# Normalisation adapter kernel: new row buffers, bias-add order and inverse standard deviation for the last two sequences

A Trainium2 kernel in raw Bass, reviewed for correctness before it was run.

## The reference

~~~python
import numpy as np
import jax
import jax.numpy as jnp
def _softmax(x, axis=-1):
    return jax.nn.softmax(x, axis=axis)
def _gelu(x):
    return jax.nn.gelu(x, approximate=True)
def _silu(x):
    return jax.nn.silu(x)
def _sigmoid(x):
    return jax.nn.sigmoid(x)
def _layernorm(x, axis=-1, eps=1e-05):
    m = jnp.mean(x, axis=axis, keepdims=True)
    v = jnp.var(x, axis=axis, keepdims=True)
    return (x - m) / jnp.sqrt(v + eps)
def _scatter_add(tgt, idx, src, axis=0):
    return tgt.at[idx].add(src)
def _segment_sum(src, seg, n):
    return jax.ops.segment_sum(src, seg, n)
kernel_name = 'mk_cond_seq_d1_seqx_r2_f2cc4d'
def setup_inputs(seed: int=0):
    np.random.seed(seed)
    _w = jnp.asarray
    def _rec_inputs():
        import jax
        import jax.numpy as jnp
        _rk = jax.random.key(seed)
        x = -1.528e-05 + 0.9999 * jax.random.normal(jax.random.fold_in(_rk, 1), (128, 128, 1024), jnp.float32)
        _lenS = 128 - jax.random.randint(jax.random.fold_in(_rk, 7), (128,), 0, max(1, 128 // 4) + 1, jnp.int32)
        _lenS2 = 128 - jax.random.randint(jax.random.fold_in(_rk, 8), (128,), 0, max(1, 128 // 4) + 1, jnp.int32)
        itok_B_1_2 = jax.random.randint(jax.random.fold_in(_rk, 11), (128,), 1, 3, jnp.int32)
        return (x, itok_B_1_2)
    x, itok_B_1_2 = _rec_inputs()
    def _L0_cond_setup():
        import jax, jax.numpy as jnp
        import numpy as np
        H = 1024
        K = 512
        R = 3
        B = 8
        S = 1024
        LN_EPS = 1e-05
        key = jax.random.key(seed)
        ks = jax.random.split(key, 8)
        sd_d = 1.0 / np.sqrt(H)
        sd_u = 1.0 / np.sqrt(K)
        return {'role': jax.random.randint(ks[0], (B,), 0, R), 'hidden_states': jax.random.normal(ks[1], (B, S, H), dtype=jnp.float32), 'W_down': jax.random.uniform(ks[2], (R, H, K), jnp.float32, -sd_d, sd_d), 'b_down': jax.random.uniform(ks[3], (R, K), jnp.float32, -sd_d, sd_d), 'W_up': jax.random.uniform(ks[4], (R, K, H), jnp.float32, -sd_u, sd_u), 'b_up': jax.random.uniform(ks[5], (R, H), jnp.float32, -sd_u, sd_u), 'gamma': jnp.ones((R, H), jnp.float32), 'beta': jnp.zeros((R, H), jnp.float32)}
    _L0_cond_all = _L0_cond_setup()
    _L0_cond_in = {k: v for k, v in _L0_cond_all.items() if k in ('W_down', 'b_down', 'W_up', 'b_up', 'gamma', 'beta')}
    del _L0_cond_all
    return {'x': x, 'itok_B_1_2': itok_B_1_2, 'L0_cond_W_down': _L0_cond_in['W_down'], 'L0_cond_b_down': _L0_cond_in['b_down'], 'L0_cond_W_up': _L0_cond_in['W_up'], 'L0_cond_b_up': _L0_cond_in['b_up'], 'L0_cond_gamma': _L0_cond_in['gamma'], 'L0_cond_beta': _L0_cond_in['beta']}
def reference(x, itok_B_1_2, L0_cond_W_down, L0_cond_b_down, L0_cond_W_up, L0_cond_b_up, L0_cond_gamma, L0_cond_beta):
    import jax
    import jax.numpy as jnp
    def _L0_cond_ref(role, hidden_states, W_down, b_down, W_up, b_up, gamma, beta):
        import jax, jax.numpy as jnp
        import numpy as np
        H = 1024
        K = 512
        R = 3
        B = 8
        S = 1024
        LN_EPS = 1e-05
        h = jnp.einsum('bsh,bhk->bsk', hidden_states, W_down[role]) + b_down[role][:, None, :]
        h = jax.nn.gelu(h, approximate=False)
        u = jnp.einsum('bsk,bkh->bsh', h, W_up[role]) + b_up[role][:, None, :]
        y = hidden_states + u
        mean = jnp.mean(y, axis=-1, keepdims=True)
        var = jnp.mean(jnp.square(y - mean), axis=-1, keepdims=True)
        yn = (y - mean) * jax.lax.rsqrt(var + LN_EPS)
        return yn * gamma[role][:, None, :] + beta[role][:, None, :]
    x = _L0_cond_ref(itok_B_1_2, x, L0_cond_W_down, L0_cond_b_down, L0_cond_W_up, L0_cond_b_up, L0_cond_gamma, L0_cond_beta)
    return x
_drawn_inputs = setup_inputs
def setup_inputs(seed=0):
    import zlib
    import numpy as np
    out = dict(_drawn_inputs(seed))
    spreads = {'L0_cond_gamma': (1.0, 0.2), 'L0_cond_beta': (0.0, 0.1)}
    factors = {'L0_cond_b_down': 8.0}
    for name, (base, spread) in spreads.items():
        noise = np.random.default_rng([zlib.crc32(name.encode()), seed]).standard_normal(out[name].shape)
        drawn = base * np.exp(spread * noise) if base else spread * noise
        out[name] = jnp.asarray(drawn.astype(out[name].dtype))
    for name, factor in factors.items():
        out[name] = (out[name] * factor).astype(out[name].dtype)
    return out
~~~

## The kernel before

This version passed the check below.

~~~python
from contextlib import ExitStack
import concourse.bass as bass
from concourse import mybir
F32 = mybir.dt.float32
F32R = mybir.dt.float32r
I32 = mybir.dt.int32
ALU = mybir.AluOpType
ACT = mybir.ActivationFunctionType
P = 128
BLK = 32
NQ = P // BLK
LN_EPS = 1e-05
NEWTON = 3
RSQRT_SEED = 0x5F3759DF - (1 << 22) - (1 << 30)
def adapter_kernel(nc, x, role, W_down, b_down, W_up, b_up, gamma, beta, out):
    B, T, H = x.shape
    R, _, K = W_down.shape
    FC, PC = H, H // 2
    assert T == P and B <= P and B % 4 == 0 and B >= 16 and R == 3
    HC = H // P
    KC = K // P
    QH = H // NQ
    QK = K // NQ
    NH = H // 512
    DN = HC * K // PC
    UN = KC * H // PC
    FD = HC * K // FC
    FU = KC * H // FC
    EARLY = FD // 2
    LATE = FD + FU // 2
    HEAD = 8
    RING = 4
    with ExitStack() as ctx:
        def sb(name, shape, dt=F32):
            return ctx.enter_context(nc.sbuf_tensor(name, shape, dt))
        def psum(name, cols):
            return ctx.enter_context(nc.psum_tensor(name, [P, cols], F32))
        def sem(name):
            return ctx.enter_context(nc.semaphore(name))
        wd_hi = sb("wd_hi", [P, 2 * HC * K], F32R)
        wd_lo = sb("wd_lo", [P, 2 * HC * K], F32R)
        wu_hi = sb("wu_hi", [P, 2 * KC * H], F32R)
        wu_lo = sb("wu_lo", [P, 2 * KC * H], F32R)
        BD, BU, GAMMA, BETA, PARAMS = 0, K, K + H, K + 2 * H, K + 3 * H
        params = sb("params", [P, 2 * PARAMS])
        x_quad = [sb(f"x_quad{i}", [P, NQ, QH]) for i in range(2)]
        xT_raw = sb("xT_raw", [P, HC, T])
        xT_hi = sb("xT_hi", [P, HC, T], F32R)
        xT_lo = sb("xT_lo", [P, HC, T], F32R)
        h = sb("h", [P, K])
        h_dram = nc.dram_tensor("h_dram", [P, K], F32, kind="Internal").ap()
        h_quad = sb("h_quad", [P, NQ, QK])
        hT_hi = sb("hT_hi", [P, KC, T], F32R)
        hT_lo = sb("hT_lo", [P, KC, T], F32R)
        row = [sb(f"row{i}", [P, H]) for i in range(RING)]
        w_raw = [sb(f"w_raw{i}", [P, PC]) for i in range(2)]
        ysum = sb("ysum", [P, 2])
        neg_mean = sb("neg_mean", [P, 2])
        sqsum = sb("sqsum", [P, 2])
        neg_half_var = sb("neg_half_var", [P, 2])
        rstd = [sb(f"rstd{n}", [P, 2]) for n in range(NEWTON + 1)]
        rstd_sq = sb("rstd_sq", [P, 2])
        factor = sb("factor", [P, 2])
        last_sum = sb("last_sum", [P, NH])
        NUMBER, WEIGHTS_AT, PARAMS_AT, WHEN_SPLIT, WHEN_LOADED, ROWS = range(6)
        table = sb("table", [1, ROWS * B + 1], I32)
        role_col = sb("role_col", [P, 1], I32)
        iota_col = sb("iota_col", [P, 1], I32)
        rank = sb("rank", [P, 1])
        key_col = sb("key_col", [P, 1])
        n_first_col = sb("n_first_col", [P, 1])
        opener = sb("opener", [P, 3])
        step_col = sb("step_col", [P, 1])
        slot_col = sb("slot_col", [P, 1])
        order_cols = sb("order_cols", [P, ROWS])
        scratch = x_quad[1][:, :, :].rearrange("p g f -> p (g f)")
        role_row, iota_row, key_row, cmp_row, onehot = (scratch[:, n * P:n * P + B] for n in range(5))
        role_row, iota_row = role_row.bitcast(I32), iota_row.bitcast(I32)
        p_down = psum("p_down", K)
        p_hT = psum("p_hT", KC * T)
        p_up = [psum(f"p_up{i}", H) for i in range(2)]
        p_sq = psum("p_sq", H)
        roles_loaded, iotas_ready = sem("roles_loaded"), sem("iotas_ready")
        sort_step, order_ready = sem("sort_step"), sem("order_ready")
        order_in_psum, table_ready = sem("order_in_psum"), sem("table_ready")
        first_raw = [sem(f"first_raw{i}") for i in range(RING)]
        first_hi, first_split = sem("first_hi"), sem("first_split")
        pool_raw = [sem(f"pool_raw{i}") for i in range(2)]
        pool_hi, pieces_split = sem("pool_hi"), sem("pieces_split")
        bias_loaded, params_loaded, slot_free = sem("bias_loaded"), sem("params_loaded"), sem("slot_free")
        quad_loaded = [sem(f"quad_loaded{i}") for i in range(2)]
        row_loaded = [sem(f"row_loaded{i}") for i in range(RING)]
        stored = [sem(f"stored{i}") for i in range(RING)]
        x_transposed, x_hi_ready, x_lo_ready = sem("x_transposed"), sem("x_hi_ready"), sem("x_lo_ready")
        down_done, biased, gelu_done = sem("down_done"), sem("biased"), sem("gelu_done")
        h_stored, h_quad_loaded = sem("h_stored"), sem("h_quad_loaded")
        h_transposed, h_hi_ready, h_lo_ready = sem("h_transposed"), sem("h_hi_ready"), sem("h_lo_ready")
        up_done, x_plus_bias, y_ready, mean_ready = sem("up_done"), sem("x_plus_bias"), sem("y_ready"), sem("mean_ready")
        squared, scaled, out_ready = sem("squared"), sem("scaled"), sem("out_ready")
        last_half_up, last_step, last_out = sem("last_half_up"), sem("last_step"), sem("last_out")
        half_var_ready = sem("half_var_ready")
        rstd_ready = [sem(f"rstd_ready{n}") for n in range(NEWTON + 1)]
        square_ready = [sem(f"square_ready{n}") for n in range(NEWTON)]
        factor_ready = [sem(f"factor_ready{n}") for n in range(NEWTON)]
        def seq(i, k, d):
            return i + k + d, 8 * i + 16 * ((k + d) // 2), (k + d) % 2
        def turn(i, k, d):
            return 4 * i + 16 * ((k + d) // RING), (k + d) % RING
        def live(b):
            return not isinstance(b, int) or 0 <= b < B
        def late(b, least):
            return not isinstance(b, int) or b >= least
        def is_last(b):
            return isinstance(b, int) and b == B - 1
        def is_step(i, k, n):
            return isinstance(i, int) and i + k == n
        def turned(i, k):
            b = i + k - 2
            return b + 1 if isinstance(b, int) and b >= B - 2 else b
        def split_h(b):
            if isinstance(b, int) and b >= B - 2:
                c = (b - B + 2) * KC
                return xT_hi[:, c:c + KC, :], xT_lo[:, c:c + KC, :]
            return hT_hi[:, :, :], hT_lo[:, :, :]
        def flat(t):
            return t.rearrange("p c t -> p (c t)")
        def pipeline(eng, body, first, last):
            for i in range(first, HEAD):
                body(i - i % RING, i % RING)
            with eng.Fori(HEAD, B - RING, RING) as i:
                for k in range(RING):
                    body(i, k)
            for i in range(B - RING, last + 1):
                body(i - i % RING, i % RING)
        def look_up(eng, line, b, least, most):
            at = line * B + b
            src = table[0:1, at:at + 1] if isinstance(b, int) else table[0:1, bass.ds(at, 1)]
            return eng.value_load(src, min_val=least, max_val=most)
        def cols(t, start, size):
            return t[:, start:start + size] if isinstance(start, int) else t[:, bass.ds(start, size)]
        wd_view = W_down.rearrange("r (q c a) k -> r q a c k", q=NQ, a=BLK)
        wu_view = W_up.rearrange("r (q c a) h -> r q a c h", q=NQ, a=BLK)
        h_view = h_dram.rearrange("(g t) (q f) -> q t g f", g=NQ, q=NQ)
        x_view = x.rearrange("b (g t) (q f) -> b q t g f", g=NQ, q=NQ)
        block = ctx.enter_context(nc.Block())
        @block.sync
        def _(sp):
            sp.dma_start(role_row[0:B, :], role.partition_broadcast(B)).then_inc(roles_loaded, 16)
            sp.dma_start(role_col[0:B, :], role.rearrange("(b o) -> b o", o=1)).then_inc(roles_loaded, 16)
            def load_first(n):
                buf = row[n % RING]
                if n >= RING:
                    sp.wait_ge(first_split, n - RING + 1)
                for q in range(NQ):
                    if n < FD:
                        w = FC // K
                        dst = buf[BLK * q:BLK * q + BLK, 0:FC].rearrange("p (c k) -> p c k", c=w)
                        sp.dma_start(dst, wd_view[R - 1, q, :, n * w:n * w + w, :]).then_inc(first_raw[n % RING], 16)
                    else:
                        sp.dma_start(buf[BLK * q:BLK * q + BLK, 0:FC], wu_view[R - 1, q, :, n - FD, :]).then_inc(
                            first_raw[n % RING], 16)
            for n in range(EARLY):
                load_first(n)
            sp.wait_ge(table_ready, 1)
            def load_row(b, ring16, ring):
                n = look_up(sp, NUMBER, b, 0, B - 1)
                if late(b, RING):
                    sp.wait_ge(stored[ring], ring16)
                else:
                    sp.wait_ge(first_split, FD + FU - RING + ring + 1)
                sp.dma_start(row[ring][:, :], x[bass.ds(n, 1), :, :].rearrange("o t h -> (o t) h")).then_inc(
                    row_loaded[ring], 16)
            def body(i, k):
                b, _, par = seq(i, k, 2)
                if live(b):
                    n = look_up(sp, NUMBER, b, 0, B - 1)
                    if late(b, 2):
                        sp.wait_ge(x_transposed, b - 1)
                    elif b == 1:
                        sp.wait_ge(table_ready, 2)
                    for q in range(NQ):
                        src = x_view[bass.ds(n, 1), q].rearrange("o t g f -> (o t) g f")
                        sp.dma_start(x_quad[par][BLK * q:BLK * q + BLK, :, :], src).then_inc(quad_loaded[par], 16)
                if isinstance(i, int) and i + k < 0:
                    for n in (range(EARLY, LATE), range(LATE, FD + FU))[i + k + 2]:
                        load_first(n)
                b, _, _ = seq(i, k, -1)
                if live(b):
                    sp.wait_ge(h_stored, 16 * b + 16)
                    if late(b, 1):
                        sp.wait_ge(h_transposed, b)
                    for q in range(NQ):
                        sp.dma_start(h_quad[BLK * q:BLK * q + BLK, :, :], h_view[q]).then_inc(h_quad_loaded, 16)
                b, _, _ = seq(i, k, -4)
                if live(b):
                    ring = turn(i, k, -4)[1]
                    n = look_up(sp, NUMBER, b, 0, B - 1)
                    if is_last(b):
                        for half in range(NH):
                            at = slice(half * 512, half * 512 + 512)
                            sp.wait_ge(last_out, half + 1)
                            sp.dma_start(out[bass.ds(n, 1), :, at].rearrange("o t h -> (o t) h"),
                                         row[ring][:, at]).then_inc(stored[ring], 16)
                    else:
                        sp.wait_ge(out_ready, b + 2)
                        sp.dma_start(out[bass.ds(n, 1), :, :].rearrange("o t h -> (o t) h"), row[ring][:, :]).then_inc(
                            stored[ring], 16)
                b, _, _ = seq(i, k, -1)
                if live(b) and not is_last(b):
                    load_row(b, *turn(i, k, -1))
                b, _, _ = seq(i, k, 0)
                if live(b):
                    if late(b, 1):
                        sp.wait_ge(h_quad_loaded, 16 * NQ * b)
                    sp.wait_ge(gelu_done, b + 1)
                    sp.dma_start(h_dram[:, :], h[:, :]).then_inc(h_stored, 16)
                if is_last(b):
                    load_row(b, 16 * (b // RING), b % RING)
            body(-2, 0)
            pipeline(sp, body, -1, B + 3)
            for ring in range(RING):
                sp.wait_ge(stored[ring], 16 * (B // RING) + (16 * (NH - 1) if ring == (B - 1) % RING else 0))
        @block.gpsimd
        def _(pool):
            pool.iota(iota_row[0:B, :], [[1, B]], base=0, channel_multiplier=0).then_inc(iotas_ready, 1)
            pool.iota(iota_col[:, :], [[0, 1]], base=0, channel_multiplier=1).then_inc(iotas_ready, 1)
            pool.memset(opener[:, 0:2], 0.0).then_inc(pieces_split, 1)
            def load_bias(step):
                at = step % 2 * PARAMS + BD
                pool.dma_start(params[:, at:at + K], b_down[R - 1 - step].partition_broadcast(P)).then_inc(bias_loaded, 16)
            def load_params(step):
                for at, src in ((BU, b_up), (GAMMA, gamma), (BETA, beta)):
                    at += step % 2 * PARAMS
                    pool.dma_start(params[:, at:at + H], src[R - 1 - step].partition_broadcast(P)).then_inc(params_loaded, 16)
            load_bias(0)
            pool.wait_ge(first_split, FD)
            load_params(0)
            pool.wait_ge(first_split, FD + FU)
            pool.wait_ge(table_ready, 2)
            n_first = pool.value_load(table[0:1, ROWS * B:ROWS * B + 1], min_val=0, max_val=B)
            def split_piece(par, raw_count, count, hi, lo, start):
                pool.wait_ge(pool_raw[par], raw_count)
                pool.tensor_copy(cols(hi, start, PC), w_raw[par][:, :]).then_inc(pool_hi, 1)
                pool.wait_ge(pool_hi, count)
                pool.tensor_tensor(cols(lo, start, PC), w_raw[par][:, :], cols(hi, start, PC).bitcast(F32),
                                   ALU.subtract).then_inc(pieces_split, 1)
            for step in range(1, R):
                r, slot = R - 1 - step, step % 2
                pool.wait_ge(bias_loaded, 16 * step)
                pool.wait_ge(params_loaded, 48 * step)
                if step == 2:
                    pool.wait_ge(first_split, FD + FU)
                    pool.wait_ge(up_done, n_first + 1)
                    pool.wait_ge(out_ready, n_first + 1)
                    pool.tensor_tensor(opener[:, 0:1], opener[:, 0:1], opener[:, 1:2], ALU.add).then_inc(slot_free, 1)
                    pool.wait_ge(slot_free, 1)
                load_bias(step)
                load_params(step)
                raw0 = (step - 1) * (DN // 2 + UN // 2) * 64
                done = (step - 1) * (DN + UN)
                with pool.Fori(0, DN // 2) as m:
                    for par in range(2):
                        for q in range(NQ):
                            src = wd_view[r, q, :, bass.ds(2 * m + par, 1), :].rearrange("a c k -> a (c k)")
                            pool.dma_start(w_raw[par][BLK * q:BLK * q + BLK, :], src).then_inc(pool_raw[par], 16)
                    for par in range(2):
                        split_piece(par, raw0 + 64 * m + 64, done + 2 * m + par + 1, wd_hi, wd_lo,
                                    slot * HC * K + 2 * PC * m + PC * par)
                    pool.wait_ge(pieces_split, done + 2 * m + 3)
                raw0 += DN // 2 * 64
                done += DN
                with pool.Fori(0, UN // 2) as m:
                    for par in range(2):
                        for q in range(NQ):
                            src = wu_view[r, q, :, bass.ds(m, 1), PC * par:PC * par + PC].rearrange("a c h -> a (c h)")
                            pool.dma_start(w_raw[par][BLK * q:BLK * q + BLK, :], src).then_inc(pool_raw[par], 16)
                    for par in range(2):
                        split_piece(par, raw0 + 64 * m + 64, done + 2 * m + par + 1, wu_hi, wu_lo,
                                    slot * KC * H + 2 * PC * m + PC * par)
                    pool.wait_ge(pieces_split, done + 2 * m + 3)
        def first_piece(n):
            buf = row[n % RING][:, 0:FC]
            count = 16 * NQ * (n // RING + 1)
            if n < FD:
                return buf, wd_hi[:, n * FC:n * FC + FC], wd_lo[:, n * FC:n * FC + FC], count
            m = n - FD
            return buf, wu_hi[:, m * FC:m * FC + FC], wu_lo[:, m * FC:m * FC + FC], count
        @block.scalar
        def _(act):
            act.wait_ge(pieces_split, 1)
            act.activation(factor[:, 0:1], opener[:, 0:1], ACT.Gelu)
            def round_first(n):
                buf, hi, lo, count = first_piece(n)
                act.wait_ge(first_raw[n % RING], count)
                act.activation(hi, buf, ACT.Copy).then_inc(first_hi, 1)
            for n in range(EARLY):
                round_first(n)
            act.wait_ge(x_transposed, 1)
            act.activation(xT_hi[:, :, :], xT_raw[:, :, :], ACT.Copy).then_inc(x_hi_ready, 1)
            for n in range(EARLY, LATE):
                round_first(n)
            def round_h(b):
                act.wait_ge(h_transposed, b + 1)
                if isinstance(b, int) and b >= B - 2:
                    act.wait_ge(down_done, B)
                elif late(b, 1):
                    act.wait_ge(up_done, b + 1)
                act.activation(flat(split_h(b)[0]), p_hT[:, :], ACT.Copy).then_inc(h_hi_ready, 1)
            def body(i, k):
                b = turned(i, k)
                if live(b):
                    round_h(b)
                b, _, par = seq(i, k, -3)
                if live(b):
                    act.wait_ge(mean_ready, b + 1)
                    act.activation(p_sq[:, :], row[turn(i, k, -3)[1]][:, :], ACT.Square, bias=neg_mean[:, par:par + 1],
                                   accum_out=sqsum[:, par:par + 1]).then_inc(squared, 1)
                b, _, par = seq(i, k, 1)
                if live(b):
                    act.wait_ge(x_transposed, b + 1)
                    act.wait_ge(down_done, b)
                    act.activation(xT_hi[:, :, :], xT_raw[:, :, :], ACT.Copy).then_inc(x_hi_ready, 1)
                b, _, par = seq(i, k, 0)
                if live(b):
                    act.wait_ge(biased, b + 1)
                    act.activation(h[:, :], h[:, :], ACT.Gelu).then_inc(gelu_done, 1)
                if is_step(i, k, B - 1):
                    round_h(B - 2)
                if isinstance(i, int) and i + k == 0:
                    for n in range(LATE, FD + FU):
                        round_first(n)
                b, _, par = seq(i, k, -3)
                if live(b):
                    one = slice(par, par + 1)
                    v = neg_half_var[:, one]
                    act.wait_ge(squared, b + 1)
                    act.activation(v, sqsum[:, one], ACT.Copy, scale=-0.5 / H, bias=-0.5 * LN_EPS).then_inc(half_var_ready, 1)
                    act.wait_ge(half_var_ready, b + 1)
                    act.activation(rstd[0][:, one].bitcast(I32), v.bitcast(I32), ACT.Copy, scale=-0.5,
                                   bias=float(RSQRT_SEED)).then_inc(rstd_ready[0], 1)
                    for n in range(NEWTON):
                        r = rstd[n][:, one]
                        act.wait_ge(rstd_ready[n], b + 1)
                        act.activation(rstd_sq[:, one], r, ACT.Square).then_inc(square_ready[n], 1)
                        act.wait_ge(square_ready[n], b + 1)
                        act.activation(factor[:, one], rstd_sq[:, one], ACT.Copy, scale=v, bias=1.5).then_inc(factor_ready[n], 1)
                        act.wait_ge(factor_ready[n], b + 1)
                        act.activation(rstd[n + 1][:, one], r, ACT.Copy, scale=factor[:, one]).then_inc(rstd_ready[n + 1], 1)
            pipeline(act, body, 0, B + 2)
        @block.vector
        def _(dve):
            steps = [0]
            def chain(*group):
                for ins in group:
                    ins.then_inc(sort_step, 1)
                steps[0] += len(group)
                dve.wait_ge(sort_step, steps[0])
            dve.wait_ge(roles_loaded, 32)
            dve.wait_ge(iotas_ready, 2)
            chain(dve.tensor_scalar(key_row[0:B, :], role_row[0:B, :], 0, R - 1, ALU.max, ALU.min),
                  dve.tensor_scalar(key_col[0:B, :], role_col[0:B, :], 0, R - 1, ALU.max, ALU.min))
            chain(dve.tensor_scalar(cmp_row[0:B, :], key_row[0:B, :], float(R - 1), None, ALU.is_equal, ALU.add,
                                    accum_out=n_first_col[0:B, :]),
                  dve.tensor_scalar(step_col[0:B, :], key_col[0:B, :], -1.0, float(R - 1), ALU.mult, ALU.add))
            chain(dve.scalar_tensor_tensor(key_row[0:B, :], key_row[0:B, :], -float(B), iota_row[0:B, :], ALU.mult, ALU.add),
                  dve.scalar_tensor_tensor(key_col[0:B, :], key_col[0:B, :], -float(B), iota_col[0:B, :], ALU.mult, ALU.add),
                  dve.tensor_scalar(slot_col[0:B, :], step_col[0:B, :], -1.0, 2.0, ALU.mult, ALU.add))
            chain(dve.tensor_scalar(cmp_row[0:B, :], key_row[0:B, :], key_col[0:B, :], None, ALU.is_lt, ALU.add,
                                    accum_out=rank[0:B, :]),
                  dve.tensor_tensor(slot_col[0:B, :], step_col[0:B, :], slot_col[0:B, :], ALU.mult))
            dve.tensor_copy(order_cols[0:B, NUMBER:NUMBER + 1], iota_col[0:B, :])
            for line, col, scale, offset in ((WEIGHTS_AT, slot_col, HC * K, 0), (PARAMS_AT, slot_col, PARAMS, 0),
                                            (WHEN_SPLIT, step_col, DN + UN, 1), (WHEN_LOADED, step_col, 16, 16)):
                dve.tensor_scalar(order_cols[0:B, line:line + 1], col[0:B, :], float(scale), float(offset), ALU.mult, ALU.add)
            dve.tensor_scalar(onehot[0:B, :], iota_row[0:B, :], rank[0:B, :], None, ALU.is_equal).then_inc(order_ready, 1)
            chain(dve.tensor_copy(table[0:1, ROWS * B:ROWS * B + 1], n_first_col[0:1, :]))
            dve.wait_ge(order_in_psum, 1)
            dve.tensor_copy(table[0:1, 0:B], p_up[1][0:1, 0:B]).then_inc(table_ready, 1)
            dve.wait_ge(order_in_psum, 2)
            dve.tensor_copy(table[0:1, B:ROWS * B], p_up[0][0:1, 0:(ROWS - 1) * B]).then_inc(table_ready, 1)
            dve.memset(opener[:, 2:3], 0.0).then_inc(out_ready, 1)
            def split_first(n):
                buf, hi, lo, _ = first_piece(n)
                dve.wait_ge(first_hi, n + 1)
                dve.tensor_tensor(lo, buf, hi.bitcast(F32), ALU.subtract).then_inc(first_split, 1)
            def transpose_x(i, k):
                b, half16, par = seq(i, k, 0)
                dve.wait_ge(quad_loaded[par], NQ * half16 + 16 * NQ)
                if late(b, 1):
                    dve.wait_ge(x_lo_ready, b)
                dve.transpose(xT_raw[:, :, :].rearrange("p c (g t) -> p g c t", g=NQ),
                              x_quad[par][:, :, :].rearrange("p g (c a) -> p g c a", a=BLK)).then_inc(x_transposed, 1)
            def split_x(b):
                dve.wait_ge(x_hi_ready, b + 1)
                dve.tensor_tensor(xT_lo[:, :, :], xT_raw[:, :, :], xT_hi[:, :, :].bitcast(F32),
                                  ALU.subtract).then_inc(x_lo_ready, 1)
            for n in range(EARLY):
                split_first(n)
            transpose_x(0, 0)
            split_x(0)
            for n in range(EARLY, LATE):
                split_first(n)
            def transpose_h(b):
                dve.wait_ge(h_quad_loaded, 16 * NQ * b + 16 * NQ)
                if late(b, 1):
                    dve.wait_ge(h_lo_ready, b)
                dve.transpose(p_hT[:, :].rearrange("p (c g t) -> p g c t", c=KC, g=NQ),
                              h_quad[:, :, :].rearrange("p g (c a) -> p g c a", a=BLK)).then_inc(h_transposed, 1)
            def subtract_h(b):
                hi, lo = split_h(b)
                dve.wait_ge(h_hi_ready, b + 1)
                dve.tensor_tensor(flat(lo), p_hT[:, :], flat(hi).bitcast(F32), ALU.subtract).then_inc(h_lo_ready, 1)
            def add_bias(b, ring16, ring, at):
                dve.wait_ge(row_loaded[ring], ring16 + 16)
                dve.tensor_tensor(row[ring][:, :], row[ring][:, :], cols(params, at + BU, H),
                                  ALU.add).then_inc(x_plus_bias, 1)
            def body(i, k):
                at = {}
                for d in (-4, -3, -2, 0):
                    b = seq(i, k, d)[0]
                    if live(b):
                        at[d] = look_up(dve, PARAMS_AT, b, 0, PARAMS)
                b = seq(i, k, 0)[0]
                if live(b):
                    when_loaded = look_up(dve, WHEN_LOADED, b, 16, 16 * R)
                b, _, par = seq(i, k, -3)
                if live(b):
                    y = row[turn(i, k, -3)[1]]
                    dve.wait_ge(up_done, b + 2)
                    dve.wait_ge(x_plus_bias, b + 1)
                    dve.scalar_tensor_tensor(y[:, :], p_up[par][:, :], 1.0, y[:, :], ALU.mult, ALU.add,
                                             accum_out=ysum[:, par:par + 1]).then_inc(y_ready, 1)
                    dve.wait_ge(y_ready, b + 1)
                    dve.tensor_scalar(neg_mean[:, par:par + 1], ysum[:, par:par + 1], -1.0 / H, None,
                                      ALU.mult).then_inc(mean_ready, 1)
                b = turned(i, k)
                if live(b):
                    transpose_h(b)
                b, _, par = seq(i, k, -4)
                if live(b):
                    y = row[turn(i, k, -4)[1]]
                    dve.wait_ge(scaled, b + 1)
                    dve.wait_ge(rstd_ready[NEWTON], b + 1)
                    dve.scalar_tensor_tensor(y[:, :], y[:, :], rstd[NEWTON][:, par:par + 1],
                                             cols(params, at[-4] + BETA, H), ALU.mult, ALU.add).then_inc(out_ready, 1)
                b = turned(i, k)
                if live(b):
                    subtract_h(b)
                if live(seq(i, k, 1)[0]):
                    transpose_x(i, k + 1)
                b = seq(i, k, 0)[0]
                if live(b):
                    dve.wait_ge(bias_loaded, when_loaded)
                    if late(b, 1):
                        dve.wait_ge(params_loaded, 3 * when_loaded)
                        dve.wait_ge(h_stored, 16 * b)
                    dve.wait_ge(down_done, b + 1)
                    dve.tensor_tensor(h[:, :], p_down[:, :], cols(params, at[0] + BD, K), ALU.add).then_inc(biased, 1)
                if is_step(i, k, B - 1):
                    transpose_h(B - 2)
                b = seq(i, k, -2)[0]
                if live(b) and not (isinstance(b, int) and b >= B - 2):
                    if not late(b, 1):
                        dve.wait_ge(params_loaded, 3 * look_up(dve, WHEN_LOADED, b, 16, 16 * R))
                    add_bias(b, *turn(i, k, -2), at[-2])
                if is_step(i, k, B - 1):
                    subtract_h(B - 2)
                if live(seq(i, k, 1)[0]):
                    split_x(seq(i, k, 1)[0])
                if isinstance(i, int) and i + k == 0:
                    for n in range(LATE, FD + FU):
                        split_first(n)
                b, _, par = seq(i, k, -3)
                if live(b):
                    y = row[turn(i, k, -3)[1]]
                    dve.wait_ge(squared, b + 1)
                    dve.scalar_tensor_tensor(y[:, :], y[:, :], neg_mean[:, par:par + 1],
                                             cols(params, at[-3] + GAMMA, H), ALU.add, ALU.mult).then_inc(scaled, 1)
                if is_step(i, k, B - 1) or is_step(i, k, B):
                    b = turned(i, k) + (1 if is_step(i, k, B - 1) else 0)
                    add_bias(b, 16 * (b // RING), b % RING, look_up(dve, PARAMS_AT, b, 0, PARAMS))
            pipeline(dve, body, 0, B + 1)
            b, par, ring = B - 1, (B - 1) % 2, (B - 1) % RING
            at_before, at_last = (look_up(dve, PARAMS_AT, n, 0, PARAMS) for n in (b - 1, b))
            y = row[ring]
            dve.wait_ge(x_plus_bias, b + 1)
            dve.wait_ge(last_half_up, 1)
            dve.scalar_tensor_tensor(y[:, 0:512], p_up[par][:, 0:512], 1.0, y[:, 0:512], ALU.mult, ALU.add,
                                     accum_out=last_sum[:, 0:1]).then_inc(last_step, 1)
            dve.wait_ge(up_done, b + 2)
            dve.scalar_tensor_tensor(y[:, 512:H], p_up[par][:, 512:H], 1.0, y[:, 512:H], ALU.mult, ALU.add,
                                     accum_out=last_sum[:, 1:2]).then_inc(last_step, 1)
            dve.wait_ge(last_step, 2)
            dve.tensor_scalar(neg_mean[:, par:par + 1], last_sum[:, 0:1], last_sum[:, 1:2], -1.0 / H, ALU.add,
                              ALU.mult).then_inc(mean_ready, 1)
            before = row[(b - 1) % RING]
            dve.wait_ge(scaled, b)
            dve.wait_ge(rstd_ready[NEWTON], b)
            dve.scalar_tensor_tensor(before[:, :], before[:, :], rstd[NEWTON][:, 1 - par:2 - par],
                                     cols(params, at_before + BETA, H), ALU.mult, ALU.add).then_inc(out_ready, 1)
            dve.wait_ge(squared, b + 1)
            dve.scalar_tensor_tensor(y[:, :], y[:, :], neg_mean[:, par:par + 1], cols(params, at_last + GAMMA, H),
                                     ALU.add, ALU.mult).then_inc(scaled, 1)
            dve.wait_ge(scaled, b + 1)
            dve.wait_ge(rstd_ready[NEWTON], b + 1)
            for half in range(NH):
                part = y[:, half * 512:half * 512 + 512]
                dve.scalar_tensor_tensor(part, part, rstd[NEWTON][:, par:par + 1], cols(params, at_last + BETA + half * 512, 512),
                                         ALU.mult, ALU.add).then_inc(last_out, 1)
        @block.tensor
        def _(pe):
            pe.wait_ge(order_ready, 1)
            pe.matmul(p_up[1][0:1, 0:B], order_cols[0:B, NUMBER:NUMBER + 1], onehot[0:B, :], start=True,
                      stop=True).then_inc(order_in_psum, 1)
            for n in range(ROWS - 1):
                mm = pe.matmul(p_up[0][0:1, n * B:n * B + B], order_cols[0:B, n + 1:n + 2], onehot[0:B, :], start=True, stop=True)
                if n == 0:
                    mm.then_inc(up_done, 1)
            mm.then_inc(order_in_psum, 1)
            pe.wait_ge(table_ready, 2)
            def product(dst, a_hi, a_lo, w_hi, w_lo, first, last):
                pe.matmul(dst, a_hi, w_hi, start=first, stop=False)
                pe.matmul(dst, a_hi, w_lo, start=False, stop=False)
                return pe.matmul(dst, a_lo, w_hi, start=False, stop=last)
            def body(i, k):
                at = {}
                for d in (-2, 0):
                    b = seq(i, k, d)[0]
                    if live(b):
                        at[d] = look_up(pe, WEIGHTS_AT, b, 0, HC * K)
                b = seq(i, k, 0)[0]
                if live(b):
                    when_split = look_up(pe, WHEN_SPLIT, b, 1, (R - 1) * (DN + UN) + 1)
                b, _, _ = seq(i, k, 0)
                if live(b):
                    pe.wait_ge(pieces_split, when_split)
                    pe.wait_ge(x_lo_ready, b + 1)
                    for c in range(HC):
                        if isinstance(b, int) and b == 0 and c % (FC // K) == 0:
                            pe.wait_ge(first_split, c // (FC // K) + 1)
                        mm = product(p_down[:, :], xT_hi[:, c, :], xT_lo[:, c, :], cols(wd_hi, at[0] + c * K, K),
                                     cols(wd_lo, at[0] + c * K, K), c == 0, c == HC - 1)
                    mm.then_inc(down_done, 1)
                b, _, par = seq(i, k, -2)
                if live(b):
                    if isinstance(b, int) and b == 0:
                        pe.wait_ge(first_split, FD + FU)
                    pe.wait_ge(h_lo_ready, b + 1)
                    if late(b, 2):
                        pe.wait_ge(y_ready, b - 1)
                    hi, lo = split_h(b)
                    for n in range(NH):
                        for c in range(KC):
                            off = at[-2] + c * H + n * 512
                            mm = product(p_up[par][:, n * 512:n * 512 + 512], hi[:, c, :], lo[:, c, :],
                                         cols(wu_hi, off, 512), cols(wu_lo, off, 512), c == 0, c == KC - 1)
                        if is_last(b) and n == 0:
                            mm.then_inc(last_half_up, 1)
                    mm.then_inc(up_done, 1)
            pipeline(pe, body, 0, B + 1)
_INS = ["x", "itok_B_1_2", "L0_cond_W_down", "L0_cond_b_down", "L0_cond_W_up", "L0_cond_b_up", "L0_cond_gamma", "L0_cond_beta"]
def kernel(**inputs):
    import numpy as _np
    import concourse.bacc as _bacc
    from concourse import mybir as _mybir
    from concourse.bass_utils import run_bass_kernel_spmd as _run
    nc = _bacc.Bacc("TRN2", target_bir_lowering=False, num_devices=1)
    arrays, args = {}, []
    for name in _INS:
        a = _np.ascontiguousarray(inputs[name])
        arrays[f"in_{name}"] = a
        args.append(nc.dram_tensor(f"in_{name}", a.shape, _mybir.dt.from_np(a.dtype), kind="ExternalInput").ap())
    out = nc.dram_tensor("out", inputs["x"].shape, _mybir.dt.float32, kind="ExternalOutput").ap()
    adapter_kernel(nc, *args, out)
    return _run(nc, [arrays], core_ids=[0]).results[0]["out"]
~~~

## The change

The change shortens the tail of the pipeline. The last two sequences no longer wait for a free ring row: once their transposes are done, `x_quad[0]` and `x_quad[1]` are idle, so the plain rows are loaded there earlier and the up-bias is added earlier. The very last sequence replaces the three-step Newton chain on the Scalar engine with a square root, whose table is fetched ahead by a dummy call, followed by a Vector reciprocal and one Newton step. Its final scale and shift run in halves, so the first half can be stored while the second is computed.

~~~diff
--- before.py
+++ after.py
@@ -61,8 +61,9 @@
         rstd = [sb(f"rstd{n}", [P, 2]) for n in range(NEWTON + 1)]
         rstd_sq = sb("rstd_sq", [P, 2])
         factor = sb("factor", [P, 2])
         last_sum = sb("last_sum", [P, NH])
+        last_std, last_seed, last_factor, last_rstd = (sb(f"last_{n}", [P, 1]) for n in ("std", "seed", "factor", "rstd"))
         NUMBER, WEIGHTS_AT, PARAMS_AT, WHEN_SPLIT, WHEN_LOADED, ROWS = range(6)
         table = sb("table", [1, ROWS * B + 1], I32)
         role_col = sb("role_col", [P, 1], I32)
         iota_col = sb("iota_col", [P, 1], I32)
@@ -97,8 +98,9 @@
         h_transposed, h_hi_ready, h_lo_ready = sem("h_transposed"), sem("h_hi_ready"), sem("h_lo_ready")
         up_done, x_plus_bias, y_ready, mean_ready = sem("up_done"), sem("x_plus_bias"), sem("y_ready"), sem("mean_ready")
         squared, scaled, out_ready = sem("squared"), sem("scaled"), sem("out_ready")
         last_half_up, last_step, last_out = sem("last_half_up"), sem("last_step"), sem("last_out")
+        last_std_ready = sem("last_std_ready")
         half_var_ready = sem("half_var_ready")
         rstd_ready = [sem(f"rstd_ready{n}") for n in range(NEWTON + 1)]
         square_ready = [sem(f"square_ready{n}") for n in range(NEWTON)]
         factor_ready = [sem(f"factor_ready{n}") for n in range(NEWTON)]
@@ -111,8 +113,12 @@
         def late(b, least):
             return not isinstance(b, int) or b >= least
         def is_last(b):
             return isinstance(b, int) and b == B - 1
+        def row_of(b, ring):
+            if isinstance(b, int) and b >= B - 2:
+                return x_quad[b % 2][:, :, :].rearrange("p g f -> p (g f)")
+            return row[ring][:, :]
         def is_step(i, k, n):
             return isinstance(i, int) and i + k == n
         def turned(i, k):
             b = i + k - 2
@@ -180,8 +186,13 @@
                         sp.wait_ge(table_ready, 2)
                     for q in range(NQ):
                         src = x_view[bass.ds(n, 1), q].rearrange("o t g f -> (o t) g f")
                         sp.dma_start(x_quad[par][BLK * q:BLK * q + BLK, :, :], src).then_inc(quad_loaded[par], 16)
+                elif B <= b < B + 2:
+                    n = look_up(sp, NUMBER, b - 2, 0, B - 1)
+                    sp.wait_ge(x_transposed, b - 1)
+                    sp.dma_start(row_of(b - 2, 0), x[bass.ds(n, 1), :, :].rearrange("o t h -> (o t) h")).then_inc(
+                        quad_loaded[par], 16)
                 if isinstance(i, int) and i + k < 0:
                     for n in (range(EARLY, LATE), range(LATE, FD + FU))[i + k + 2]:
                         load_first(n)
                 b, _, _ = seq(i, k, -1)
@@ -199,24 +210,22 @@
                         for half in range(NH):
                             at = slice(half * 512, half * 512 + 512)
                             sp.wait_ge(last_out, half + 1)
                             sp.dma_start(out[bass.ds(n, 1), :, at].rearrange("o t h -> (o t) h"),
-                                         row[ring][:, at]).then_inc(stored[ring], 16)
+                                         row_of(b, ring)[:, at]).then_inc(stored[ring], 16)
                     else:
                         sp.wait_ge(out_ready, b + 2)
-                        sp.dma_start(out[bass.ds(n, 1), :, :].rearrange("o t h -> (o t) h"), row[ring][:, :]).then_inc(
+                        sp.dma_start(out[bass.ds(n, 1), :, :].rearrange("o t h -> (o t) h"), row_of(b, ring)).then_inc(
                             stored[ring], 16)
                 b, _, _ = seq(i, k, -1)
-                if live(b) and not is_last(b):
+                if live(b) and not (isinstance(b, int) and b >= B - 2):
                     load_row(b, *turn(i, k, -1))
                 b, _, _ = seq(i, k, 0)
                 if live(b):
                     if late(b, 1):
                         sp.wait_ge(h_quad_loaded, 16 * NQ * b)
                     sp.wait_ge(gelu_done, b + 1)
                     sp.dma_start(h_dram[:, :], h[:, :]).then_inc(h_stored, 16)
-                if is_last(b):
-                    load_row(b, 16 * (b // RING), b % RING)
             body(-2, 0)
             pipeline(sp, body, -1, B + 3)
             for ring in range(RING):
                 sp.wait_ge(stored[ring], 16 * (B // RING) + (16 * (NH - 1) if ring == (B - 1) % RING else 0))
@@ -312,9 +321,9 @@
                     round_h(b)
                 b, _, par = seq(i, k, -3)
                 if live(b):
                     act.wait_ge(mean_ready, b + 1)
-                    act.activation(p_sq[:, :], row[turn(i, k, -3)[1]][:, :], ACT.Square, bias=neg_mean[:, par:par + 1],
+                    act.activation(p_sq[:, :], row_of(b, turn(i, k, -3)[1]), ACT.Square, bias=neg_mean[:, par:par + 1],
                                    accum_out=sqsum[:, par:par + 1]).then_inc(squared, 1)
                 b, _, par = seq(i, k, 1)
                 if live(b):
                     act.wait_ge(x_transposed, b + 1)
@@ -325,13 +334,21 @@
                     act.wait_ge(biased, b + 1)
                     act.activation(h[:, :], h[:, :], ACT.Gelu).then_inc(gelu_done, 1)
                 if is_step(i, k, B - 1):
                     round_h(B - 2)
+                    act.activation(last_std[:, :], opener[:, 1:2], ACT.Sqrt)
                 if isinstance(i, int) and i + k == 0:
                     for n in range(LATE, FD + FU):
                         round_first(n)
                 b, _, par = seq(i, k, -3)
-                if live(b):
+                if is_last(b):
+                    v = neg_half_var[:, par:par + 1]
+                    act.wait_ge(squared, b + 1)
+                    act.activation(v, sqsum[:, par:par + 1], ACT.Copy, scale=-0.5 / H,
+                                   bias=-0.5 * LN_EPS).then_inc(half_var_ready, 1)
+                    act.wait_ge(half_var_ready, b + 1)
+                    act.activation(last_std[:, :], v, ACT.Sqrt, scale=-2.0).then_inc(last_std_ready, 1)
+                elif live(b):
                     one = slice(par, par + 1)
                     v = neg_half_var[:, one]
                     act.wait_ge(squared, b + 1)
                     act.activation(v, sqsum[:, one], ACT.Copy, scale=-0.5 / H, bias=-0.5 * LN_EPS).then_inc(half_var_ready, 1)
@@ -410,26 +427,29 @@
                 hi, lo = split_h(b)
                 dve.wait_ge(h_hi_ready, b + 1)
                 dve.tensor_tensor(flat(lo), p_hT[:, :], flat(hi).bitcast(F32), ALU.subtract).then_inc(h_lo_ready, 1)
             def add_bias(b, ring16, ring, at):
-                dve.wait_ge(row_loaded[ring], ring16 + 16)
-                dve.tensor_tensor(row[ring][:, :], row[ring][:, :], cols(params, at + BU, H),
+                if isinstance(b, int) and b >= B - 2:
+                    dve.wait_ge(quad_loaded[b % 2], 16 * NQ * (B // 2) + 16)
+                else:
+                    dve.wait_ge(row_loaded[ring], ring16 + 16)
+                dve.tensor_tensor(row_of(b, ring), row_of(b, ring), cols(params, at + BU, H),
                                   ALU.add).then_inc(x_plus_bias, 1)
             def body(i, k):
                 at = {}
-                for d in (-4, -3, -2, 0):
+                for d in (-4, -3, -2, -1, 0):
                     b = seq(i, k, d)[0]
-                    if live(b):
+                    if live(b) and (d != -1 or is_step(i, k, B - 1)):
                         at[d] = look_up(dve, PARAMS_AT, b, 0, PARAMS)
                 b = seq(i, k, 0)[0]
                 if live(b):
                     when_loaded = look_up(dve, WHEN_LOADED, b, 16, 16 * R)
                 b, _, par = seq(i, k, -3)
                 if live(b):
-                    y = row[turn(i, k, -3)[1]]
+                    y = row_of(b, turn(i, k, -3)[1])
                     dve.wait_ge(up_done, b + 2)
-                    dve.wait_ge(x_plus_bias, b + 1)
-                    dve.scalar_tensor_tensor(y[:, :], p_up[par][:, :], 1.0, y[:, :], ALU.mult, ALU.add,
+                    dve.wait_ge(x_plus_bias, b + 2 if isinstance(b, int) and b == B - 3 else b + 1)
+                    dve.scalar_tensor_tensor(y, p_up[par][:, :], 1.0, y, ALU.mult, ALU.add,
                                              accum_out=ysum[:, par:par + 1]).then_inc(y_ready, 1)
                     dve.wait_ge(y_ready, b + 1)
                     dve.tensor_scalar(neg_mean[:, par:par + 1], ysum[:, par:par + 1], -1.0 / H, None,
                                       ALU.mult).then_inc(mean_ready, 1)
@@ -437,12 +457,12 @@
                 if live(b):
                     transpose_h(b)
                 b, _, par = seq(i, k, -4)
                 if live(b):
-                    y = row[turn(i, k, -4)[1]]
+                    y = row_of(b, turn(i, k, -4)[1])
                     dve.wait_ge(scaled, b + 1)
                     dve.wait_ge(rstd_ready[NEWTON], b + 1)
-                    dve.scalar_tensor_tensor(y[:, :], y[:, :], rstd[NEWTON][:, par:par + 1],
+                    dve.scalar_tensor_tensor(y, y, rstd[NEWTON][:, par:par + 1],
                                              cols(params, at[-4] + BETA, H), ALU.mult, ALU.add).then_inc(out_ready, 1)
                 b = turned(i, k)
                 if live(b):
                     subtract_h(b)
@@ -453,8 +473,10 @@
                     dve.wait_ge(bias_loaded, when_loaded)
                     if late(b, 1):
                         dve.wait_ge(params_loaded, 3 * when_loaded)
                         dve.wait_ge(h_stored, 16 * b)
+                    if is_last(b):
+                        add_bias(b - 1, 0, 0, at[-1])
                     dve.wait_ge(down_done, b + 1)
                     dve.tensor_tensor(h[:, :], p_down[:, :], cols(params, at[0] + BD, K), ALU.add).then_inc(biased, 1)
                 if is_step(i, k, B - 1):
                     transpose_h(B - 2)
@@ -471,19 +493,18 @@
                     for n in range(LATE, FD + FU):
                         split_first(n)
                 b, _, par = seq(i, k, -3)
                 if live(b):
-                    y = row[turn(i, k, -3)[1]]
+                    y = row_of(b, turn(i, k, -3)[1])
                     dve.wait_ge(squared, b + 1)
-                    dve.scalar_tensor_tensor(y[:, :], y[:, :], neg_mean[:, par:par + 1],
+                    dve.scalar_tensor_tensor(y, y, neg_mean[:, par:par + 1],
                                              cols(params, at[-3] + GAMMA, H), ALU.add, ALU.mult).then_inc(scaled, 1)
-                if is_step(i, k, B - 1) or is_step(i, k, B):
-                    b = turned(i, k) + (1 if is_step(i, k, B - 1) else 0)
-                    add_bias(b, 16 * (b // RING), b % RING, look_up(dve, PARAMS_AT, b, 0, PARAMS))
+                if is_step(i, k, B - 1):
+                    add_bias(B - 1, 0, 0, at[0])
             pipeline(dve, body, 0, B + 1)
             b, par, ring = B - 1, (B - 1) % 2, (B - 1) % RING
             at_before, at_last = (look_up(dve, PARAMS_AT, n, 0, PARAMS) for n in (b - 1, b))
-            y = row[ring]
+            y = row_of(b, ring)
             dve.wait_ge(x_plus_bias, b + 1)
             dve.wait_ge(last_half_up, 1)
             dve.scalar_tensor_tensor(y[:, 0:512], p_up[par][:, 0:512], 1.0, y[:, 0:512], ALU.mult, ALU.add,
                                      accum_out=last_sum[:, 0:1]).then_inc(last_step, 1)
@@ -492,22 +513,36 @@
                                      accum_out=last_sum[:, 1:2]).then_inc(last_step, 1)
             dve.wait_ge(last_step, 2)
             dve.tensor_scalar(neg_mean[:, par:par + 1], last_sum[:, 0:1], last_sum[:, 1:2], -1.0 / H, ALU.add,
                               ALU.mult).then_inc(mean_ready, 1)
-            before = row[(b - 1) % RING]
+            before = row_of(b - 1, 0)
             dve.wait_ge(scaled, b)
             dve.wait_ge(rstd_ready[NEWTON], b)
             dve.scalar_tensor_tensor(before[:, :], before[:, :], rstd[NEWTON][:, 1 - par:2 - par],
                                      cols(params, at_before + BETA, H), ALU.mult, ALU.add).then_inc(out_ready, 1)
+            def scale(half):
+                at = half * 512
+                dve.scalar_tensor_tensor(y[:, at:at + 512], y[:, at:at + 512], neg_mean[:, par:par + 1],
+                                         cols(params, at_last + GAMMA + at, 512), ALU.add, ALU.mult).then_inc(scaled, 1)
+            def finish(half):
+                at = half * 512
+                dve.wait_ge(scaled, b + 1 + half)
+                dve.scalar_tensor_tensor(y[:, at:at + 512], y[:, at:at + 512], last_rstd[:, :],
+                                         cols(params, at_last + BETA + at, 512), ALU.mult, ALU.add).then_inc(last_out, 1)
             dve.wait_ge(squared, b + 1)
-            dve.scalar_tensor_tensor(y[:, :], y[:, :], neg_mean[:, par:par + 1], cols(params, at_last + GAMMA, H),
-                                     ALU.add, ALU.mult).then_inc(scaled, 1)
-            dve.wait_ge(scaled, b + 1)
-            dve.wait_ge(rstd_ready[NEWTON], b + 1)
-            for half in range(NH):
-                part = y[:, half * 512:half * 512 + 512]
-                dve.scalar_tensor_tensor(part, part, rstd[NEWTON][:, par:par + 1], cols(params, at_last + BETA + half * 512, 512),
-                                         ALU.mult, ALU.add).then_inc(last_out, 1)
+            scale(0)
+            dve.wait_ge(last_std_ready, 1)
+            dve.reciprocal(last_seed[:, :], last_std[:, :]).then_inc(last_step, 1)
+            dve.wait_ge(last_step, 3)
+            dve.tensor_scalar(last_factor[:, :], last_seed[:, :], last_seed[:, :], neg_half_var[:, par:par + 1], ALU.mult,
+                              ALU.mult).then_inc(last_step, 1)
+            dve.wait_ge(last_step, 4)
+            dve.tensor_scalar(last_rstd[:, :], last_factor[:, :], 1.5, last_seed[:, :], ALU.add,
+                              ALU.mult).then_inc(last_step, 1)
+            dve.wait_ge(last_step, 5)
+            finish(0)
+            scale(1)
+            finish(1)
         @block.tensor
         def _(pe):
             pe.wait_ge(order_ready, 1)
             pe.matmul(p_up[1][0:1, 0:B], order_cols[0:B, NUMBER:NUMBER + 1], onehot[0:B, :], start=True,
~~~

## The check

The check is the build for the chip, then a run in the instruction-level simulator with its race detector on. The run must end, and the outputs must be finite and agree with the reference within bounds. The ways it can end:

A. it passes
B. a data race: two accesses to the same memory (SBUF, PSUM or DRAM) that nothing orders, a PSUM bank conflict among them
C. a semaphore race: a wait that different increments can meet, or an increment or clear that is not ordered with a wait and can change what the wait sees
D. deadlock or hang: instructions wait on each other for ever, whether the build finds the cycle, the simulator stops, or the run times out
E. NaN or inf turns up in an output or on the way
F. wrong values: finite, but they differ from the reference by more than the check allows
G. a read of memory that was never written or still holds another tile's data, or an access out of bounds
H. the build refuses the kernel: no space, an operand or instruction that the hardware rules do not allow, or a check of the builder such as low-precision accumulation
I. the chip stops the program with an error

## The review, before the run

Numbers used: B=128, RING=4, NQ=4, HEAD=8. Steps 8–123 run inside `Fori`; steps 124 and later are Python ints. Every new `b >= B - 2` or `is_last` branch is therefore decided statically, and symbolic `b` falls through to the old `row[ring]`.

**Reuse of `x_quad`.** At SP steps 126 and 127, `elif B <= b < B + 2` loads rows 126 and 127 into `x_quad[0]` and `x_quad[1]`. The guard `sp.wait_ge(x_transposed, b - 1)` asks for 127 and 128. Those counts follow the transposes of 126 and 127, the last readers of each buffer. Nothing writes these buffers later except the row's own arithmetic. Safe.

**`quad_loaded` counts.** Each parity receives 64 sequences × 4 DMAs × 16 = 4096, then 16 more. `add_bias` waits for `16 * NQ * (B // 2) + 16` = 4112. All earlier increments landed before the new DMA is issued, because the transpose waited for 4096. No ambiguous wait.

**Order of `x_plus_bias`.** This place deserves the least trust.
- Step 126 adds row 124, giving 125.
- Step 127 adds 126 (giving 126), then 125 (127), then 127 (128).
- `y(124)` waits for 125.
- `y(125)` has the special `b + 2` = 127, which covers the swapped order.
- `y(126)` waits for 127 and the tail for 128.

All are correct. The index `at[-1]` is looked up exactly at step 127, where it is used. The parameter wait there is for sequence 127, which covers 126 because the order is sorted.

**Deadlock.**
- DVE step 127 needs the row-126 load. SP issues it at the top of step 126, after DVE step 125 and after the GELU of 125.
- Row 127's load is at the top of SP step 127. It needs DVE step 126 and `gelu_done` 127, both earlier than the DVE's step-127 adds.
- `transpose_h(126)` needs the h_quad load of 126 in SP step 127, which needs the store of h for 126 (behind `gelu_done` 127) and `transpose_h(125)`, earlier on the DVE.
- SP's `gelu_done` 128 comes after that load.

No cycle.

**Ring semaphores.** `row_loaded[2]` and `row_loaded[3]` get one increment fewer, and their last waiters were removed with them. Stores still increment `stored[ring]`, so the final waits of 512 (528 for ring 3) are met.

**Last sequence, ACT.** The dummy `Sqrt` reads `opener[:, 1:2]`, set to zero by Pool behind `pieces_split` 1; later Pool code writes only column 0. It comes after the last GELU. The second write of `last_std` is on the same engine, with several self-waits between. `Sqrt(-2·v)` has a positive input, var + eps, and waits for `half_var_ready` 128. `rstd_ready[NEWTON]` reaches 127, which is all that the tail asks for row 126.

**Last sequence, DVE.** `last_step` runs 1 to 5, and each dependent small operation waits for its producer. `neg_half_var` is covered by `last_std_ready`. `scaled` is 127 before the tail; the halves make it 128 and 129, matching `b + 1 + half`. Both scales follow `squared` 128, so ACT has finished reading the row. The store of half 0 overlaps writes to half 1 only, on disjoint columns.

**Numerics.** The seed is 1/std, `last_factor` is seed²·(−0.5(var+eps)), and the result is (factor+1.5)·seed. That is a correct Newton step, and it absorbs the table error of `Sqrt`.

**Build.** The large tensors take 204 KiB per partition; the table and small columns bring it to about 207.8 KiB if tiles are rounded to 32 bytes. The Trainium skill's SBUF page puts usable space at about 208 KiB on trn2. Four new columns add about 128 bytes, which should fit but with a thin margin. `tensor_scalar` now mixes an immediate with a pointer scalar in the reverse of the earlier order, an ordinary form. PSUM allocation is unchanged, and semaphores number about 62.

Chances: A 88%, B 3%, C 2%, D 2%, E 0.5%, F 1%, G 0.5%, H 2.5%, I 0.5%.

Forecast: A

## The result

The version passed the check. It also gave the right result on a Trainium2 chip.

## An earlier try

An earlier version of this change deadlocked:

~~~text
DeadlockException: Deadlock detected!
simulate(): machine quiescent with 5 timeline(s) still parked — deadlock:
  core 0 I-2219: parked on SemWait { wait: SyncWait { sync_type: semaphore, id: 137, ant_name: Some("h_transposed"), wait_mode: sem_ge_imm, wait_value: Some(128), wait_reg: None }, receive_overhead_ns: 4 }
  core 0 I-3885: parked on SemWait { wait: SyncWait { sync_type: semaphore, id: 136, ant_name: Some("h_quad_loaded"), wait_mode: sem_ge_imm, wait_value: Some(8192), wait_reg: None }, receive_overhead_ns: 11 }
  core 0 I-7281: parked on SemWait { wait: SyncWait { sync_type: semaphore, id: 139, ant_name: Some("h_lo_ready"), wait_mode: sem_ge_imm, wait_value: Some(128), wait_reg: None }, receive_overhead_ns: 12 }
  core 0 I-7382: parked on SemWait { wait: SyncWait { sync_type: semaphore, id: 96, ant_name: Some("barrier_Pool_Activation_PE_DVE_SP_gather"), wait_mode: sem_ge_imm, wait_value: Some(4), wait_reg: None }, receive_overhead_ns: 8 }
  core 0 I-7535: parked on SemWait { wait: SyncWait { sync_type: semaphore, id: 129, ant_name: Some("x_transposed"), wait_mode: sem_ge_imm, wait_value: Some(129), wait_reg: None }, receive_overhead_ns: 0 }
[cut]
~~~

From that version to this one:

~~~diff
--- before.py
+++ after.py
@@ -187,7 +187,7 @@
                     for q in range(NQ):
                         src = x_view[bass.ds(n, 1), q].rearrange("o t g f -> (o t) g f")
                         sp.dma_start(x_quad[par][BLK * q:BLK * q + BLK, :, :], src).then_inc(quad_loaded[par], 16)
-                elif b >= B:
+                elif B <= b < B + 2:
                     n = look_up(sp, NUMBER, b - 2, 0, B - 1)
                     sp.wait_ge(x_transposed, b - 1)
                     sp.dma_start(row_of(b - 2, 0), x[bass.ds(n, 1), :, :].rearrange("o t h -> (o t) h")).then_inc(
~~~

## Which parts matter

Each of these was run through the same check:

- the change without its part at lines 184 to 218 (from `if isinstance(i, int) and i + k < 0:`) of the kernel before: deadlocked ("DeadlockException: Deadlock detected! / simulate(): machine quiescent with 6 timeline(s) still parked — deadlock: /   core 0 I-1201: parked on SemWait { wait: SyncWait { sync_type: semaphore, id: 134, ant_name: Some("gelu_done"), wait_mode: sem_ge_imm, wait_value: Some(128), wait_reg: None }, receive_overhead_ns: 0 }")
- the change without its part at lines 485 to 509 (from `y = row[ring]`) of the kernel before: deadlocked ("DeadlockException: Deadlock detected! / simulate(): machine quiescent with 5 timeline(s) still parked — deadlock: /   core 0 I-7300: parked on SemWait { wait: SyncWait { sync_type: semaphore, id: 97, ant_name: Some("barrier_Pool_Activation_PE_DVE_SP_release"), wait_mode: sem_ge_imm, wait_value: Some(1), wait_reg: None }, receive_overhead_ns: 4 }")

## Why

**Loading the last two rows into `x_quad`.** On SP, `b` runs two ahead of the step, so `elif B <= b < B + 2:` fires at steps 126 and 127, with `b` 128 and 129. There `sp.wait_ge(x_transposed, b - 1)` asks for 127 and 128. The transposes of sequences 126 and 127 bring the counter to exactly those values, and they are the last reads of the quads held in `x_quad[0]` and `x_quad[1]`. The overwrite is therefore ordered behind the reads.

**The upper bound of that branch.** `pipeline(sp, body, -1, B + 3)` goes on to step 131, so `b` reaches 133. The earlier try had `elif b >= B:`. At step 128 it has `b` = 130 and waits for `x_transposed` 129, which nothing can reach, because 128 transposes are issued.

That wait stands at the top of SP's step 128. The load of `h_quad` for sequence 127 stands later in the same step. So SP never issues the load, and the other engines follow:
- DVE parks on `h_quad_loaded` 8192 (16·4·127 + 64), in `transpose_h(127)`.
- ACT parks on `h_transposed` 128, in `round_h(127)`.
- PE parks on `h_lo_ready` 128, before the up product of sequence 127.

All four values are in the tool message. The one-line fix removed the deadlock.

**Load and consumer belong together.** Each parity of `quad_loaded` gets 64·64 = 4096 from the quads and 16 from the new row load. That meets `16 * NQ * (B // 2) + 16` = 4112.

With the SP part left out, the extra 16 never comes. In DVE's step 127, `add_bias(b - 1, 0, 0, at[-1])` stands before the add that signals `biased` 128. ACT's GELU of 127 needs that signal, and SP needs `gelu_done` 128. The run printed SP parked on exactly that value. The DVE's own park on `quad_loaded` is read from the code, since that line was not printed.

**The last inverse deviation.** ACT's `is_last` branch no longer raises `rstd_ready`, so `rstd_ready[NEWTON]` ends at 127. The new tail asks for 127 for sequence 126. For sequence 127 it relies on `last_std_ready`.

With the tail part left out, the old `dve.wait_ge(rstd_ready[NEWTON], b + 1)` asks for 128, and that run deadlocked. The printed line shows only an engine at the end barrier. That DVE is stuck on `rstd_ready`, and SP behind it on `last_out`, follows from the code.

**Bias order.** Step 127 adds rows 126, 125 and 127, in that order, taking `x_plus_bias` from 125 to 128. Row 125 is therefore complete at 127, and `b + 2 if isinstance(b, int) and b == B - 3` waits for that. Waiting for 126 would be met by row 126's add and would not prove row 125 done (not run).

**Tail chain.** Waits for `last_step` 3, 4 and 5 stand between the reciprocal, the two Newton operations and `finish(0)`. `scale` raises `scaled` to 128 and 129, and `finish` waits for `b + 1 + half`. Half 0 may be on its way out while half 1 is written, because the columns are disjoint.

**Numerics.** `last_rstd` is (1.5 − 0.5(var+eps)·seed²)·seed, one Newton step from 1/sqrt. The outputs agreed in the check and on the chip. How much error the step removed was not measured.

**Not settled.** No run varied the `b - 1` guard, the 4112 count or the `b + 2` count. No timing is shown.

## On a chip

A simulator pass does not by itself show how accurate the silicon's `Sqrt` table is. For dependent Vector operations, the Trainium skill's page "VectorE: DVE Perf Modes" reports stale per-partition scalars on trn2 where producer and consumer are consecutive operations with no semaphore between them. The tail waits between each such pair, and the version gave the right result on a Trainium2 chip.

## The review in hindsight

The forecast was right. What decided it was matching the new waits with the number of increments that exist: `quad_loaded` 4112, `x_plus_bias` 127 for row 125, and "`rstd_ready[NEWTON]` reaches 127, which is all that the tail asks for row 126". The runs with a part left out deadlocked and, as read from the code, they did so where the first and the last of these pairs come apart.

There is one real gap. The review said the new load runs "At SP steps 126 and 127", which is right, but its deadlock section stopped at step 127 and never walked steps 128 to 131. There the branch must be false, or SP waits for `x_transposed` 129. The earlier try failed at that point. The upper bound `b < B + 2` was quoted without saying what it prevents. The loop end in `pipeline(sp, body, -1, B + 3)` shows it before any run.

## What to carry to other kernels

When a pipelined body gains a branch for steps past the normal range, follow it to the loop's very last trip: an open-ended condition can wait for a count that no engine will produce, ahead of work that others need. When a load or a computed value moves to a new buffer or semaphore, move its consumer's wait in the same change and compare the final count with the awaited value. Here a missing producer and an out-of-date consumer each ended in deadlock.
